# A change to a kernel

A Trainium2 kernel in Tile. Each change is traced through the code before it is run; then its result is given, and at the end why.

## The kernel

This version passes the check below.

~~~python
from contextlib import ExitStack
import concourse.bass as bass
import concourse.tile as tile
from concourse import mybir
from concourse.bass import ds
from concourse.bass_isa import ReduceOp
from concourse.masks import make_identity
from concourse._compat import with_exitstack
F32 = mybir.dt.float32
F16 = mybir.dt.float16
BF16 = mybir.dt.bfloat16
I32 = mybir.dt.int32
U16 = mybir.dt.uint16
U32 = mybir.dt.uint32
AF = mybir.ActivationFunctionType
ALU = mybir.AluOpType
AX = mybir.AxisListType
PSUM = bass.MemoryType.PSUM
BIG = 1.0e30
SLOPE = 0.2
EPS = 1.0e-5
@with_exitstack
def gnn_ffn_kernel(
    ctx: ExitStack,
    tc: tile.TileContext,
    x: bass.AP,
    src: bass.AP,
    dst: bass.AP,
    gW1: bass.AP,
    ga_src1: bass.AP,
    ga_dst1: bass.AP,
    gb1: bass.AP,
    gW2: bass.AP,
    ga_src2: bass.AP,
    ga_dst2: bass.AP,
    gb2: bass.AP,
    Wqkv: bass.AP,
    Wproj: bass.AP,
    Wrouter: bass.AP,
    W1: bass.AP,
    W2: bass.AP,
    ln1_g: bass.AP,
    ln1_b: bass.AP,
    ln2_g: bass.AP,
    ln2_b: bass.AP,
    out: bass.AP,
):
    nc = tc.nc
    N, D = x.shape
    E = src.shape[0]
    P = 128
    T = 125
    NT = N // T
    DC = D // P
    DH = D // 2
    H, HD = 12, 64
    NE = Wrouter.shape[1]
    FF = W1.shape[2]
    FC = FF // P
    SUB = 8
    GE = SUB * P
    NG = -(-E // GE)
    assert NT * T == N and DC * P == D and FC * P == FF and DH <= 512
    BANKS = [(c, min(512, N - c)) for c in range(0, N, 512)]
    NCK = len(BANKS)
    CW = -(-N // NCK)
    CHUNKS = [(c, min(CW, N - c)) for c in range(0, N, CW)]
    const = ctx.enter_context(tc.tile_pool(name="const", bufs=1))
    big = ctx.enter_context(tc.tile_pool(name="big", bufs=1))
    wpool = ctx.enter_context(tc.tile_pool(name="w", bufs=1))
    small = ctx.enter_context(tc.tile_pool(name="small", bufs=3))
    ident = const.tile([P, P], F32, name="ident")
    make_identity(nc, ident)
    eps = const.tile([P, 1], F32, name="eps")
    nc.vector.memset(eps, EPS)
    iota8 = const.tile([T, NE], F32, name="iota8")
    nc.gpsimd.iota(iota8, pattern=[[1, NE]], base=0, channel_multiplier=0,
                   allow_small_or_imprecise_dtypes=True)
    def load_big_weight(w, name):
        t = wpool.tile([P, DC, D], F32, tag="w", name=name)
        nc.sync.dma_start(t, w.rearrange("(c p) f -> p c f", p=P))
        return t
    def ln_stats(row):
        st = small.tile([T, 2, 6], F32, tag="st", name="st")
        for s in range(2):
            nc.vector.bn_stats(st[:, s, :], row[:, s * DH:(s + 1) * DH])
        mv = small.tile([T, 2], F32, tag="mv", name="mv")
        nc.vector.bn_aggr(mv, st.rearrange("p a b -> p (a b)"))
        sd = small.tile([T, 1], F32, tag="sd", name="sd")
        nc.scalar.activation(sd, mv[:, 1:2], AF.Sqrt, bias=eps[:T])
        rstd = small.tile([T, 1], F32, tag="rstd", name="rstd")
        nc.vector.reciprocal(rstd, sd)
        return mv[:, 0:1], rstd
    def ln_apply(o, row, mean, rstd):
        nc.vector.tensor_scalar(o, row, mean, rstd, ALU.subtract, ALU.mult)
    def transpose_rows(psum, row, evict):
        for c0 in range(0, DC, 3):
            pt = psum.tile([P, 4, P], F32, tag="tr", name="ptr")
            for c in range(c0, c0 + 3):
                nc.tensor.transpose(pt[:, c - c0, :T], row[:, c * P:(c + 1) * P], ident[:T, :T])
            evict(c0, 3, pt)
    xs = big.tile([T, NT, D], F32, tag="X", name="xs")
    with tc.tile_pool(name="cnt", bufs=1) as cpool:
        cnt = cpool.tile([T, NT, N], U16, name="cnt")
        with tc.tile_pool(name="edge", bufs=1) as ep, \
                tc.tile_pool(name="onehot", bufs=2) as op, \
                tc.tile_pool(name="eps1", bufs=1, space=PSUM) as eps1, \
                tc.tile_pool(name="eps2", bufs=2, space=PSUM) as eps2:
            rows = {}
            for name, e, pad, eng in (("d", dst, N - 1, nc.sync), ("s", src, -1, nc.scalar)):
                ri = ep.tile([NG, GE], I32, name=f"ri_{name}")
                nc.vector.memset(ri, pad)
                full = E // GE
                eng.dma_start(ri[:full], e[0:full * GE].rearrange("(g e) -> g e", e=GE))
                if full < NG:
                    eng.dma_start(ri[full:NG, 0:E - full * GE],
                                  e[full * GE:E].rearrange("(g e) -> g e", g=1))
                rf = ep.tile([NG, GE], F32, name=f"rf_{name}")
                nc.vector.tensor_copy(rf, ri)
                rows[name] = rf
            for t in range(NT):
                eng = nc.sync if t % 2 == 0 else nc.scalar
                eng.dma_start(xs[:, t, :], x[t * T:(t + 1) * T, :])
            gw = load_big_weight(gW1, "gw1")
            iota = ep.tile([P, N], F16, name="iota")
            nc.gpsimd.iota(iota, pattern=[[1, N]], base=0, channel_multiplier=0,
                           allow_small_or_imprecise_dtypes=True)
            mx = ep.tile([NG, 2], F32, name="mx")
            nc.vector.tensor_reduce(mx[:, 0:1], rows["d"], AX.X, ALU.max)
            nc.vector.tensor_reduce(mx[:, 1:2], rows["d"], AX.X, ALU.min)
            first = ep.tile([NG, NT], F32, name="first")
            nc.gpsimd.iota(first, pattern=[[T, NT]], base=0, channel_multiplier=0,
                           allow_small_or_imprecise_dtypes=True)
            gup = ep.tile([NG, 1], F32, name="gup")
            nc.gpsimd.iota(gup, pattern=[[0, 1]], base=1, channel_multiplier=1,
                           allow_small_or_imprecise_dtypes=True)
            gdn = ep.tile([NG, 1], F32, name="gdn")
            nc.gpsimd.iota(gdn, pattern=[[0, 1]], base=NG, channel_multiplier=-1,
                           allow_small_or_imprecise_dtypes=True)
            ta = ep.tile([NG, NT], F32, name="ta")
            nc.vector.tensor_scalar(ta, first, mx[:, 0:1], None, ALU.is_le)
            tb = ep.tile([NG, NT], F32, name="tb")
            nc.vector.tensor_scalar(tb, first, float(T), mx[:, 1:2], ALU.add, ALU.is_gt)
            nc.vector.tensor_mul(ta, ta, tb)
            span = ep.tile([P, 2, NT], F32, name="span")
            nc.vector.memset(span, 0.0)
            nc.vector.tensor_scalar(span[:NG, 0, :], ta, gdn, None, ALU.mult)
            nc.vector.tensor_scalar(span[:NG, 1, :], ta, gup, None, ALU.mult)
            spanr = ep.tile([P, 2, NT], F32, name="spanr")
            nc.gpsimd.partition_all_reduce(
                spanr.rearrange("p a b -> p (a b)"), span.rearrange("p a b -> p (a b)"), P, ReduceOp.max)
            nc.vector.tensor_scalar(spanr[0:1, 0, :], spanr[0:1, 0, :], -1.0, float(NG), ALU.mult, ALU.add)
            nc.vector.tensor_tensor(spanr[0:1, 0, :], spanr[0:1, 0, :], spanr[0:1, 1, :], ALU.min)
            spani = ep.tile([1, 2, NT], I32, name="spani")
            nc.vector.tensor_copy(spani, spanr[0:1])
            col = {}
            for name in ("d", "s"):
                pe = eps1.tile([P, SUB, NG], F32, tag="pe", name=f"pe_{name}")
                for k in range(SUB):
                    nc.tensor.transpose(pe[:, k, :], rows[name][:, k * P:(k + 1) * P], ident[:NG, :NG])
                ct = ep.tile([P, SUB, NG], F32, name=f"col_{name}")
                nc.vector.tensor_copy(ct, pe)
                col[name] = ct
            nc.vector.memset(cnt, 0)
            for t in range(NT):
                lo = nc.values_load(spani[0:1, 0, t:t + 1], min_val=0, max_val=NG - 1)
                hi = nc.values_load(spani[0:1, 1, t:t + 1], min_val=0, max_val=NG)
                with tc.For_i(lo, hi, 1) as g:
                    ohd = op.tile([P, SUB, T], BF16, tag="ohd", name="ohd")
                    ohs = op.tile([P, SUB, N], BF16, tag="ohs", name="ohs")
                    for k in range(SUB):
                        nc.vector.tensor_scalar(ohd[:, k, :], iota[:, t * T:(t + 1) * T],
                                                col["d"][:, k, ds(g, 1)], None, ALU.is_equal)
                        nc.vector.tensor_scalar(ohs[:, k, :], iota,
                                                col["s"][:, k, ds(g, 1)], None, ALU.is_equal)
                    pc = eps2.tile([T, NCK * 512], F32, tag="pc", name="pc")
                    for k in range(SUB):
                        for c, w in BANKS:
                            nc.tensor.matmul(pc[:, c:c + w], ohd[:, k, :], ohs[:, k, c:c + w],
                                             start=(k == 0), stop=(k == SUB - 1))
                    nc.vector.tensor_tensor(cnt[:, t, :], cnt[:, t, :], pc[:, :N], ALU.add)
            for t in range(NT):
                d = cnt[:, t, t * T:(t + 1) * T]
                nc.vector.tensor_tensor(d, d, ident[:T, :T], ALU.add)
        with tc.tile_pool(name="gwork", bufs=2) as gp, \
                tc.tile_pool(name="gvec", bufs=1) as gv, \
                tc.tile_pool(name="gpo", bufs=2, space=PSUM) as gpo, \
                tc.tile_pool(name="gpt", bufs=3, space=PSUM) as gpt:
            def evict_to(xT, t, func=None):
                def evict(c0, n, pt):
                    o = xT[:, c0:c0 + n, t * T:(t + 1) * T]
                    if func is not None:
                        nc.scalar.activation(o, pt[:, :n, :T], func)
                    elif c0 == 0:
                        nc.scalar.copy(o, pt[:, :n, :T])
                    else:
                        nc.vector.tensor_copy(o, pt[:, :n, :T])
                return evict
            xT = big.tile([P, DC, N], F32, tag="A", name="xnT")
            for t in range(NT):
                mean, rstd = ln_stats(xs[:, t, :])
                xn = gp.tile([T, D], F32, tag="row", name="xn")
                ln_apply(xn, xs[:, t, :], mean, rstd)
                transpose_rows(gpt, xn, evict_to(xT, t))
            def gat_layer(layer, xT, w, a_src, a_dst, b):
                vec = gv.tile([T, 3, D], F32, tag="vec", name=f"vec{layer}")
                for i, a in enumerate((a_src, a_dst, b)):
                    nc.scalar.dma_start(vec[:, i, :], bass.AP(tensor=a.tensor, offset=a.offset,
                                                              ap=[[0, T], [1, D]]))
                h = big.tile([T, NT, D], F32, tag="B", name=f"h{layer}")
                es = gv.tile([T, 2, NT], F32, tag="es", name=f"es{layer}")
                for t in range(NT):
                    po = gpo.tile([T, 2, 512], F32, tag="po", name="ph")
                    for s in range(2):
                        for c in range(DC):
                            nc.tensor.matmul(po[:, s, :DH], xT[:, c, t * T:(t + 1) * T],
                                             w[:, c, s * DH:(s + 1) * DH],
                                             start=(c == 0), stop=(c == DC - 1))
                    nc.scalar.copy(h[:, t, :].rearrange("p (s d) -> p s d", s=2), po[:, :, :DH])
                    for i in range(2):
                        scr = gp.tile([T, D], F32, tag="row", name="scr")
                        nc.vector.scalar_tensor_tensor(scr, h[:, t, :], 1.0, vec[:, i, :],
                                                       op0=ALU.mult, op1=ALU.mult,
                                                       accum_out=es[:, i, t:t + 1])
                esb = gv.tile([T, N], F32, tag="esb", name=f"esb{layer}")
                for t0 in range(0, NT, 4):
                    n = min(4, NT - t0)
                    pt = gpt.tile([P, 4, P], F32, tag="tr", name="pes")
                    for t in range(t0, t0 + n):
                        nc.tensor.transpose(pt[:T, t - t0, :T],
                                            es[:, 0, t:t + 1].to_broadcast([T, T]), ident[:T, :T])
                    nc.scalar.copy(esb[:, t0 * T:(t0 + n) * T].rearrange("p (a b) -> p a b", b=T),
                                   pt[:T, :n, :T])
                for t in range(NT):
                    ed = es[:, 1, t:t + 1]
                    e = gp.tile([T, N], F32, tag="e", name="e", bufs=3)
                    nc.vector.tensor_scalar(e, cnt[:, t, :], 0.0, -BIG, ALU.is_equal, ALU.mult)
                    mx = small.tile([T, 1], F32, tag="mx", name="mx")
                    nc.vector.tensor_tensor_reduce(out=e, in0=e, in1=esb, scale=1.0, scalar=-3.0e38,
                                                   op0=ALU.add, op1=ALU.max, accum_out=mx)
                    nm = small.tile([T, 1], F32, tag="nm", name="nm")
                    nc.vector.tensor_scalar(nm, mx, ed, -1.0, ALU.add, ALU.mult)
                    nc.vector.scalar_tensor_tensor(nm, nm, SLOPE, nm, op0=ALU.mult, op1=ALU.min)
                    nc.scalar.activation(e, e, AF.Identity, bias=ed)
                    nc.vector.scalar_tensor_tensor(e, e, SLOPE, e, op0=ALU.mult, op1=ALU.max)
                    nc.scalar.activation(e, e, AF.Exp, bias=nm)
                    z = small.tile([T, 1], F32, tag="z", name="z")
                    nc.vector.scalar_tensor_tensor(e, e, 1.0, cnt[:, t, :], op0=ALU.mult,
                                                   op1=ALU.mult, accum_out=z)
                    rz = small.tile([T, 1], F32, tag="rz", name="rz")
                    nc.vector.reciprocal(rz, z)
                    wT = gp.tile([T, NT, T], F32, tag="wT", name="wT")
                    for j0 in range(0, NT, 4):
                        n = min(4, NT - j0)
                        pt = gpt.tile([P, 4, P], F32, tag="tr", name="pw")
                        for j in range(j0, j0 + n):
                            nc.tensor.transpose(pt[:T, j - j0, :T], e[:, j * T:(j + 1) * T],
                                                ident[:T, :T])
                        if j0 == 4:
                            nc.vector.tensor_copy(wT[:, j0:j0 + n, :], pt[:T, :n, :T])
                        else:
                            nc.scalar.copy(wT[:, j0:j0 + n, :], pt[:T, :n, :T])
                    po = gpo.tile([T, 2, 512], F32, tag="po", name="pagg")
                    for s in range(2):
                        for j in range(NT):
                            nc.tensor.matmul(po[:, s, :DH], wT[:, j, :], h[:, j, s * DH:(s + 1) * DH],
                                             start=(j == 0), stop=(j == NT - 1))
                    o = gp.tile([T, D], F32, tag="row", name="o")
                    nc.vector.scalar_tensor_tensor(
                        o.rearrange("p (s d) -> p s d", s=2), po[:, :, :DH], rz,
                        vec[:, 2, :].rearrange("p (s d) -> p s d", s=2), op0=ALU.mult, op1=ALU.add)
                    yield t, o
            x1T = None
            for t, o in gat_layer(1, xT, gw, ga_src1, ga_dst1, gb1):
                if t == 0:
                    x1T = big.tile([P, DC, N], F32, tag="A", name="x1T")
                    gw = load_big_weight(gW2, "gw2")
                transpose_rows(gpt, o, evict_to(x1T, t, AF.Relu))
            for t, o in gat_layer(2, x1T, gw, ga_src2, ga_dst2, gb2):
                nc.vector.tensor_add(xs[:, t, :], xs[:, t, :], o)
    lnp = const.tile([P, 4, DC], F32, name="lnp")
    for i, a in enumerate((ln1_g, ln1_b, ln2_g, ln2_b)):
        nc.scalar.dma_start(lnp[:, i, :], a.rearrange("(c p) -> p c", p=P))
    wr = const.tile([P, DC, NE], F32, name="wr")
    nc.scalar.dma_start(wr, Wrouter.rearrange("(c p) e -> p c e", p=P))
    st0 = const.tile([T, 2, NT], F32, name="st0")
    with tc.tile_pool(name="att", bufs=2) as ap, \
            tc.tile_pool(name="att1", bufs=1) as ap1, \
            tc.tile_pool(name="aps", bufs=2, space=PSUM) as aps, \
            tc.tile_pool(name="apt", bufs=2, space=PSUM) as apt:
        def affine(xT, t, i):
            def evict(c0, n, pt):
                for c in range(c0, c0 + n):
                    nc.scalar.activation(xT[:, c, t * T:(t + 1) * T], pt[:, c - c0, :T], AF.Identity,
                                         scale=lnp[:, i, c:c + 1], bias=lnp[:, i + 1, c:c + 1])
            return evict
        wv = wpool.tile([P, DC, D], F32, tag="w", name="wv")
        nc.sync.dma_start(wv, Wqkv[:, 2 * D:3 * D].rearrange("(c p) f -> p c f", p=P))
        yT = big.tile([P, DC, N], F32, tag="A", name="yT")
        for t in range(NT):
            mean, rstd = ln_stats(xs[:, t, :])
            nc.vector.tensor_copy(st0[:, 0, t:t + 1], mean)
            nc.vector.tensor_copy(st0[:, 1, t:t + 1], rstd)
            y = ap.tile([T, D], F32, tag="row", name="y")
            ln_apply(y, xs[:, t, :], mean, rstd)
            mean, rstd = ln_stats(y)
            ln_apply(y, y, mean, rstd)
            transpose_rows(apt, y, affine(yT, t, 0))
        v = big.tile([T, NT, D], F32, tag="B", name="v")
        for t in range(NT):
            for s in range(2):
                pv = apt.tile([P, 512], F32, tag="tr", name="pv")
                for c in range(DC):
                    nc.tensor.matmul(pv[:T, :DH], yT[:, c, t * T:(t + 1) * T],
                                     wv[:, c, s * DH:(s + 1) * DH],
                                     start=(c == 0), stop=(c == DC - 1))
                if s == 0:
                    nc.scalar.copy(v[:, t, s * DH:(s + 1) * DH], pv[:T, :DH])
                else:
                    nc.vector.tensor_copy(v[:, t, s * DH:(s + 1) * DH], pv[:T, :DH])
        wp = load_big_weight(Wproj, "wp")
        aT = ap1.tile([P, DC, N], F32, name="aT")
        QG = 2
        for p in range(DC):
            wqk = ap.tile([P, DC, 2, P], F32, tag="wqk", name="wqk")
            for i in range(2):
                nc.sync.dma_start(wqk[:, :, i, :], Wqkv[:, i * D + p * P:i * D + (p + 1) * P].rearrange(
                    "(c p) f -> p c f", p=P))
            qk = ap.tile([P, 2, N], F32, tag="qk", name="qk")
            for i in range(2):
                for c0, w in CHUNKS:
                    pq = apt.tile([P, 512], F32, tag="tr", name="pq")
                    for c in range(DC):
                        nc.tensor.matmul(pq[:, :w], wqk[:, c, i, :], yT[:, c, c0:c0 + w],
                                         start=(c == 0), stop=(c == DC - 1))
                    if i == 0:
                        nc.scalar.mul(qk[:, i, c0:c0 + w], pq[:, :w], HD ** -0.5)
                    else:
                        nc.vector.tensor_copy(qk[:, i, c0:c0 + w], pq[:, :w])
            for q0 in range(0, NT, QG):
                pTs = []
                for hh in range(2):
                    r = hh * HD
                    pT = ap.tile([T, NT, QG * T], F32, tag="pT", name="pT")
                    pTs.append(pT)
                    for qi in range(QG):
                        q = q0 + qi
                        ps = aps.tile([T, NCK * 512], F32, tag="ps", name="ps")
                        for c0, w in BANKS:
                            nc.tensor.matmul(ps[:, c0:c0 + w], qk[r:r + HD, 0, q * T:(q + 1) * T],
                                             qk[r:r + HD, 1, c0:c0 + w], start=True, stop=True)
                        nm = small.tile([T, 1], F32, tag="nm", name="anm")
                        nc.vector.tensor_reduce(nm, ps[:, :N], AX.X, ALU.max, negate=True)
                        e = ap.tile([T, N], F32, tag="e", name="ae")
                        z = small.tile([T, 1], F32, tag="z", name="az")
                        nc.scalar.activation(e, ps[:, :N], AF.Exp, bias=nm, accum_out=z)
                        rz = small.tile([T, 1], F32, tag="rz", name="arz")
                        nc.vector.reciprocal(rz, z)
                        nc.vector.tensor_scalar(e, e, rz, None, ALU.mult)
                        for j0 in range(0, NT, 4):
                            n = min(4, NT - j0)
                            pt = apt.tile([P, 4, P], F32, tag="tr", name="pp")
                            for j in range(j0, j0 + n):
                                nc.tensor.transpose(pt[:T, j - j0, :T], e[:, j * T:(j + 1) * T],
                                                    ident[:T, :T])
                            o = pT[:, j0:j0 + n, qi * T:(qi + 1) * T]
                            if j0 == 4:
                                nc.vector.tensor_copy(o, pt[:T, :n, :T])
                            else:
                                nc.scalar.copy(o, pt[:T, :n, :T])
                pav = apt.tile([P, 512], F32, tag="tr", name="pav")
                for hh in range(2):
                    hd0 = (2 * p + hh) * HD
                    for j in range(NT):
                        nc.tensor.matmul(pav[hh * HD:(hh + 1) * HD, :QG * T], v[:, j, hd0:hd0 + HD],
                                         pTs[hh][:, j, :], start=(j == 0), stop=(j == NT - 1))
                nc.vector.tensor_copy(aT[:, p, q0 * T:(q0 + QG) * T], pav[:, :QG * T])
        y2 = big.tile([T, NT, D], F32, tag="A", name="y2")
        fT = big.tile([P, DC, N], F32, tag="B", name="fT")
        top = const.tile([T, NT, 8], F32, name="top")
        at = const.tile([T, NT, 8], U32, name="at")
        for t in range(NT):
            ln_apply(y2[:, t, :], xs[:, t, :], st0[:, 0, t:t + 1], st0[:, 1, t:t + 1])
            for s in range(2):
                po = apt.tile([P, 512], F32, tag="tr", name="po")
                for c in range(DC):
                    nc.tensor.matmul(po[:T, :DH], aT[:, c, t * T:(t + 1) * T],
                                     wp[:, c, s * DH:(s + 1) * DH],
                                     start=(c == 0), stop=(c == DC - 1))
                o = y2[:, t, s * DH:(s + 1) * DH]
                nc.vector.tensor_add(o, o, po[:T, :DH])
            mean, rstd = ln_stats(y2[:, t, :])
            yn = ap.tile([T, D], F32, tag="row", name="yn")
            ln_apply(yn, y2[:, t, :], mean, rstd)
            transpose_rows(apt, yn, affine(fT, t, 2))
            pl = apt.tile([P, 512], F32, tag="tr", name="pl")
            for c in range(DC):
                nc.tensor.matmul(pl[:T, :NE], fT[:, c, t * T:(t + 1) * T], wr[:, c, :],
                                 start=(c == 0), stop=(c == DC - 1))
            lg = small.tile([T, NE], F32, tag="lg", name="lg")
            nc.vector.tensor_copy(lg, pl[:T, :NE])
            nc.vector.max(top[:, t, :], lg)
            nc.vector.max_index(at[:, t, :], top[:, t, :], lg)
    with tc.tile_pool(name="moe", bufs=2) as mp, \
            tc.tile_pool(name="gate", bufs=1) as gate, \
            tc.tile_pool(name="mph", bufs=4, space=PSUM) as mph, \
            tc.tile_pool(name="mpo", bufs=2, space=PSUM) as mpo:
        we = gate.tile([T, NT, NE], F32, name="we")
        pr = gate.tile([T, 2, NT], F32, name="pr")
        atf = gate.tile([T, 2, NT], F32, name="atf")
        for i in range(2):
            nc.vector.tensor_copy(atf[:, i, :], at[:, :, i])
        nc.vector.tensor_sub(pr[:, 1, :], top[:, :, 1], top[:, :, 0])
        nc.scalar.activation(pr[:, 1, :], pr[:, 1, :], AF.Exp)
        nc.vector.tensor_scalar_add(pr[:, 0, :], pr[:, 1, :], 1.0)
        nc.vector.reciprocal(pr[:, 0, :], pr[:, 0, :])
        nc.vector.tensor_mul(pr[:, 1, :], pr[:, 1, :], pr[:, 0, :])
        oh = gate.tile([T, 2, NT, NE], F32, name="oh")
        for i in range(2):
            nc.vector.tensor_tensor(oh[:, i], iota8[:, None, :].to_broadcast([T, NT, NE]),
                                    atf[:, i, :, None].to_broadcast([T, NT, NE]), ALU.is_equal)
            nc.vector.tensor_tensor(oh[:, i], oh[:, i],
                                    pr[:, i, :, None].to_broadcast([T, NT, NE]), ALU.mult)
        nc.vector.tensor_add(we, oh[:, 0], oh[:, 1])
        for e in range(NE):
            w1 = mp.tile([P, DC, FF], F32, tag="w1", name="w1")
            nc.sync.dma_start(w1, W1[e].rearrange("(c p) f -> p c f", p=P))
            w2 = mp.tile([P, FC, D], F32, tag="w2", name="w2")
            nc.sync.dma_start(w2, W2[e].rearrange("(c p) f -> p c f", p=P))
            hT = mp.tile([P, FC, N], F32, tag="hT", name="hT")
            for f in range(FC):
                for c0, w in CHUNKS:
                    ph = mph.tile([P, 512], F32, tag="ph", name="phe")
                    for c in range(DC):
                        nc.tensor.matmul(ph[:, :w], w1[:, c, f * P:(f + 1) * P], fT[:, c, c0:c0 + w],
                                         start=(c == 0), stop=(c == DC - 1))
                    nc.scalar.activation(hT[:, f, c0:c0 + w], ph[:, :w], AF.Gelu)
            for t in range(NT):
                po = mpo.tile([T, 2, 512], F32, tag="po", name="poe")
                for s in range(2):
                    for f in range(FC):
                        nc.tensor.matmul(po[:, s, :DH], hT[:, f, t * T:(t + 1) * T],
                                         w2[:, f, s * DH:(s + 1) * DH],
                                         start=(f == 0), stop=(f == FC - 1))
                acc = y2[:, t, :].rearrange("p (s d) -> p s d", s=2)
                nc.vector.scalar_tensor_tensor(acc, po[:, :, :DH], we[:, t, e:e + 1], acc,
                                               op0=ALU.mult, op1=ALU.add)
                if e == NE - 1:
                    nc.vector.tensor_add(y2[:, t, :], y2[:, t, :], xs[:, t, :])
                    nc.sync.dma_start(out[t * T:(t + 1) * T, :], y2[:, t, :])
_INS = ['x', 'src', 'dst', 'L0_gnn_W1', 'L0_gnn_att_src1', 'L0_gnn_att_dst1', 'L0_gnn_b1',
        'L0_gnn_W2', 'L0_gnn_att_src2', 'L0_gnn_att_dst2', 'L0_gnn_b2', 'L0_ffn_Wqkv',
        'L0_ffn_Wproj', 'L0_ffn_Wrouter', 'L0_ffn_W1', 'L0_ffn_W2', 'L0_ffn_ln1_g',
        'L0_ffn_ln1_b', 'L0_ffn_ln2_g', 'L0_ffn_ln2_b']
_OUTS = [((1250, 768), 'float32')]
def kernel(**inputs):
    import numpy as _np
    import concourse.bacc as _bacc
    import concourse.tile as _tile
    from concourse import mybir as _mybir
    from concourse.bass_utils import run_bass_kernel_spmd as _run
    nc = _bacc.Bacc("TRN2", target_bir_lowering=False, num_devices=1)
    arrays, args = {}, []
    for name in _INS:
        a = _np.ascontiguousarray(inputs[name])
        arrays[f"in_{name}_dram"] = a
        args.append(nc.dram_tensor(f"in_{name}_dram", a.shape, _mybir.dt.from_np(a.dtype), kind="ExternalInput").ap())
    for i, (shape, dtype) in enumerate(_OUTS):
        dt = _mybir.dt.from_np(_np.dtype(dtype))
        args.append(nc.dram_tensor(f"out_{i}_dram", shape, dt, kind="ExternalOutput").ap())
    with _tile.TileContext(nc) as tc:
        gnn_ffn_kernel(tc, *args)
    r = _run(nc, [arrays], core_ids=[0])
    got = tuple(r.results[0][f"out_{i}_dram"] for i in range(len(_OUTS)))
    return got[0]
~~~

## The check

Each version is built for the chip and then run in the instruction-level simulator with its race detector on. The run must end, and the outputs must be finite and agree with the reference within bounds. A version can fail by a data race, a semaphore race, a deadlock, NaN or inf, wrong values, a read of memory that it has not written, or a refusal by the build. The simulator fills memory that was never written with NaN and refuses most reads of bytes that still belong to an earlier tile. Tile gives a tile its slot at its first write; tiles of one tag take their slots in the order in which the code first writes them, while other ready work may be reordered; a deadlock over slots is found when the kernel is built.

## Change 1, to the kernel above

~~~diff
--- before.py
+++ after.py
@@ -61,14 +61,22 @@
     GE = SUB * P
     NG = -(-E // GE)
     assert NT * T == N and DC * P == D and FC * P == FF and DH <= 512
+    CAP = 512
+    REG = 10 * P
+    assert REG >= N and CAP % P == 0
     BANKS = [(c, min(512, N - c)) for c in range(0, N, 512)]
     NCK = len(BANKS)
     CW = -(-N // NCK)
     CHUNKS = [(c, min(CW, N - c)) for c in range(0, N, CW)]
     const = ctx.enter_context(tc.tile_pool(name="const", bufs=1))
     big = ctx.enter_context(tc.tile_pool(name="big", bufs=1))
-    wpool = ctx.enter_context(tc.tile_pool(name="w", bufs=1))
     small = ctx.enter_context(tc.tile_pool(name="small", bufs=3))
+    dram = ctx.enter_context(tc.tile_pool(name="dram", bufs=1, space=bass.MemoryType.DRAM))
+    xd = dram.tile([NE * REG, D], F32, name="xd")
+    od = dram.tile([NE * REG, D], F32, name="od")
+    early = ctx.enter_context(ExitStack())
+    ab = early.enter_context(tc.tile_pool(name="ab", bufs=1))
+    wpool = early.enter_context(tc.tile_pool(name="w", bufs=1))
     ident = const.tile([P, P], F32, name="ident")
     make_identity(nc, ident)
     eps = const.tile([P, 1], F32, name="eps")
@@ -122,6 +130,14 @@
                 eng = nc.sync if t % 2 == 0 else nc.scalar
                 eng.dma_start(xs[:, t, :], x[t * T:(t + 1) * T, :])
             gw = load_big_weight(gW1, "gw1")
+            zero = ep.tile([P, D], F32, name="zero")
+            nc.vector.memset(zero, 0.0)
+            for e in range(NE):
+                eng = nc.sync if e % 2 == 0 else nc.scalar
+                eng.dma_start(xd[e * REG:(e + 1) * REG, :].rearrange("(p r) d -> p r d", p=P),
+                              zero[:, None, :].to_broadcast([P, REG // P, D]))
+                eng.dma_start(od[e * REG + CAP:(e + 1) * REG, :].rearrange("(p r) d -> p r d", p=P),
+                              zero[:, None, :].to_broadcast([P, (REG - CAP) // P, D]))
             iota = ep.tile([P, N], F16, name="iota")
             nc.gpsimd.iota(iota, pattern=[[1, N]], base=0, channel_multiplier=0,
                            allow_small_or_imprecise_dtypes=True)
@@ -196,7 +212,7 @@
                     else:
                         nc.vector.tensor_copy(o, pt[:, :n, :T])
                 return evict
-            xT = big.tile([P, DC, N], F32, tag="A", name="xnT")
+            xT = ab.tile([P, DC, N], F32, tag="A", name="xnT")
             for t in range(NT):
                 mean, rstd = ln_stats(xs[:, t, :])
                 xn = gp.tile([T, D], F32, tag="row", name="xn")
@@ -207,7 +223,7 @@
                 for i, a in enumerate((a_src, a_dst, b)):
                     nc.scalar.dma_start(vec[:, i, :], bass.AP(tensor=a.tensor, offset=a.offset,
                                                               ap=[[0, T], [1, D]]))
-                h = big.tile([T, NT, D], F32, tag="B", name=f"h{layer}")
+                h = ab.tile([T, NT, D], F32, tag="B", name=f"h{layer}")
                 es = gv.tile([T, 2, NT], F32, tag="es", name=f"es{layer}")
                 for t in range(NT):
                     po = gpo.tile([T, 2, 512], F32, tag="po", name="ph")
@@ -273,7 +289,7 @@
             x1T = None
             for t, o in gat_layer(1, xT, gw, ga_src1, ga_dst1, gb1):
                 if t == 0:
-                    x1T = big.tile([P, DC, N], F32, tag="A", name="x1T")
+                    x1T = ab.tile([P, DC, N], F32, tag="A", name="x1T")
                     gw = load_big_weight(gW2, "gw2")
                 transpose_rows(gpt, o, evict_to(x1T, t, AF.Relu))
             for t, o in gat_layer(2, x1T, gw, ga_src2, ga_dst2, gb2):
@@ -284,6 +300,9 @@
     wr = const.tile([P, DC, NE], F32, name="wr")
     nc.scalar.dma_start(wr, Wrouter.rearrange("(c p) e -> p c e", p=P))
     st0 = const.tile([T, 2, NT], F32, name="st0")
+    top = const.tile([T, NT, 8], F32, name="top")
+    slot = const.tile([T, NT, 2], I32, name="slot")
+    more = const.tile([1, 1], I32, name="more")
     with tc.tile_pool(name="att", bufs=2) as ap, \
             tc.tile_pool(name="att1", bufs=1) as ap1, \
             tc.tile_pool(name="aps", bufs=2, space=PSUM) as aps, \
@@ -296,7 +315,7 @@
             return evict
         wv = wpool.tile([P, DC, D], F32, tag="w", name="wv")
         nc.sync.dma_start(wv, Wqkv[:, 2 * D:3 * D].rearrange("(c p) f -> p c f", p=P))
-        yT = big.tile([P, DC, N], F32, tag="A", name="yT")
+        yT = ab.tile([P, DC, N], F32, tag="A", name="yT")
         for t in range(NT):
             mean, rstd = ln_stats(xs[:, t, :])
             nc.vector.tensor_copy(st0[:, 0, t:t + 1], mean)
@@ -306,7 +325,7 @@
             mean, rstd = ln_stats(y)
             ln_apply(y, y, mean, rstd)
             transpose_rows(apt, y, affine(yT, t, 0))
-        v = big.tile([T, NT, D], F32, tag="B", name="v")
+        v = ab.tile([T, NT, D], F32, tag="B", name="v")
         for t in range(NT):
             for s in range(2):
                 pv = apt.tile([P, 512], F32, tag="tr", name="pv")
@@ -375,79 +394,168 @@
                         nc.tensor.matmul(pav[hh * HD:(hh + 1) * HD, :QG * T], v[:, j, hd0:hd0 + HD],
                                          pTs[hh][:, j, :], start=(j == 0), stop=(j == NT - 1))
                 nc.vector.tensor_copy(aT[:, p, q0 * T:(q0 + QG) * T], pav[:, :QG * T])
-        y2 = big.tile([T, NT, D], F32, tag="A", name="y2")
-        fT = big.tile([P, DC, N], F32, tag="B", name="fT")
-        top = const.tile([T, NT, 8], F32, name="top")
-        at = const.tile([T, NT, 8], U32, name="at")
+        mats = ap.tile([T, 2, T], F32, tag="e", name="mats")
+        ones, before = mats[:, 0, :], mats[:, 1, :]
+        nc.vector.memset(ones, 1.0)
+        nc.gpsimd.iota(before, pattern=[[1, T]], base=0, channel_multiplier=-1,
+                       allow_small_or_imprecise_dtypes=True)
+        nc.vector.tensor_scalar(before, before, 0.0, None, ALU.is_gt)
+        y2s = ab.tile([T, NT, D], F32, tag="A", name="y2s")
+        fTs = ab.tile([P, DC, N], F32, tag="B", name="fTs")
         for t in range(NT):
-            ln_apply(y2[:, t, :], xs[:, t, :], st0[:, 0, t:t + 1], st0[:, 1, t:t + 1])
+            y2 = y2s[:, t, :]
+            fT = fTs[:, :, t * T:(t + 1) * T]
+            ln_apply(y2, xs[:, t, :], st0[:, 0, t:t + 1], st0[:, 1, t:t + 1])
             for s in range(2):
                 po = apt.tile([P, 512], F32, tag="tr", name="po")
                 for c in range(DC):
                     nc.tensor.matmul(po[:T, :DH], aT[:, c, t * T:(t + 1) * T],
                                      wp[:, c, s * DH:(s + 1) * DH],
                                      start=(c == 0), stop=(c == DC - 1))
-                o = y2[:, t, s * DH:(s + 1) * DH]
+                o = y2[:, s * DH:(s + 1) * DH]
                 nc.vector.tensor_add(o, o, po[:T, :DH])
-            mean, rstd = ln_stats(y2[:, t, :])
+            mean, rstd = ln_stats(y2)
             yn = ap.tile([T, D], F32, tag="row", name="yn")
-            ln_apply(yn, y2[:, t, :], mean, rstd)
-            transpose_rows(apt, yn, affine(fT, t, 2))
+            ln_apply(yn, y2, mean, rstd)
+            nc.vector.tensor_add(xs[:, t, :], xs[:, t, :], y2)
+            transpose_rows(apt, yn, affine(fTs, t, 2))
             pl = apt.tile([P, 512], F32, tag="tr", name="pl")
             for c in range(DC):
-                nc.tensor.matmul(pl[:T, :NE], fT[:, c, t * T:(t + 1) * T], wr[:, c, :],
+                nc.tensor.matmul(pl[:T, :NE], fT[:, c, :], wr[:, c, :],
                                  start=(c == 0), stop=(c == DC - 1))
             lg = small.tile([T, NE], F32, tag="lg", name="lg")
             nc.vector.tensor_copy(lg, pl[:T, :NE])
             nc.vector.max(top[:, t, :], lg)
-            nc.vector.max_index(at[:, t, :], top[:, t, :], lg)
-    with tc.tile_pool(name="moe", bufs=2) as mp, \
+            at = small.tile([T, 8], U32, tag="at", name="at")
+            nc.vector.max_index(at, top[:, t, :], lg)
+            atf = small.tile([T, 2], F32, tag="atf", name="atf")
+            nc.vector.tensor_copy(atf, at[:, 0:2])
+            oh = small.tile([T, 2, NE], F32, tag="oh", name="oh")
+            for i in range(2):
+                nc.vector.tensor_scalar(oh[:, i, :], iota8, atf[:, i:i + 1], None, ALU.is_equal)
+            both = small.tile([T, NE], F32, tag="both", name="both")
+            nc.vector.tensor_add(both, oh[:, 0, :], oh[:, 1, :])
+            pr = apt.tile([P, 512], F32, tag="tr", name="prk")
+            nc.tensor.matmul(pr[:T, :NE], before, both, start=True, stop=(t == 0))
+            if t > 0:
+                nc.tensor.matmul(pr[:T, :NE], ones, seen, start=False, stop=True)
+            new = small.tile([T, NE], F32, tag="seen", name="seen")
+            if t == 0:
+                nc.vector.tensor_copy(new, both)
+            else:
+                nc.vector.tensor_add(new, seen, both)
+            seen = new
+            rank = small.tile([T, 2], F32, tag="rank", name="rank")
+            for i in range(2):
+                nc.vector.scalar_tensor_tensor(oh[:, i, :], oh[:, i, :], 1.0, pr[:T, :NE],
+                                               op0=ALU.mult, op1=ALU.mult, accum_out=rank[:, i:i + 1])
+            nc.vector.scalar_tensor_tensor(rank, atf, float(REG), rank, op0=ALU.mult, op1=ALU.add)
+            nc.vector.tensor_copy(slot[:, t, :], rank)
+            for i in range(2):
+                nc.gpsimd.indirect_dma_start(
+                    out=xd, out_offset=bass.IndirectOffsetOnAxis(ap=slot[:, t, i:i + 1], axis=0),
+                    in_=yn, in_offset=None)
+        pn = apt.tile([P, 512], F32, tag="tr", name="pn")
+        nc.tensor.matmul(pn[:T, :NE], ones, seen, start=True, stop=True)
+        most = small.tile([T, 1], F32, tag="most", name="most")
+        nc.vector.tensor_reduce(most, pn[:T, :NE], AX.X, ALU.max)
+        nc.vector.tensor_scalar(most, most, float(CAP), float(NE), ALU.is_gt, ALU.mult)
+        nc.vector.tensor_copy(more, most[0:1])
+    early.close()
+    with tc.tile_pool(name="moe", bufs=2, reuse_waits="tile") as mp, \
             tc.tile_pool(name="gate", bufs=1) as gate, \
-            tc.tile_pool(name="mph", bufs=4, space=PSUM) as mph, \
+            tc.tile_pool(name="mpt", bufs=2, space=PSUM) as mpt, \
+            tc.tile_pool(name="mph", bufs=2, space=PSUM) as mph, \
             tc.tile_pool(name="mpo", bufs=2, space=PSUM) as mpo:
-        we = gate.tile([T, NT, NE], F32, name="we")
         pr = gate.tile([T, 2, NT], F32, name="pr")
-        atf = gate.tile([T, 2, NT], F32, name="atf")
-        for i in range(2):
-            nc.vector.tensor_copy(atf[:, i, :], at[:, :, i])
         nc.vector.tensor_sub(pr[:, 1, :], top[:, :, 1], top[:, :, 0])
         nc.scalar.activation(pr[:, 1, :], pr[:, 1, :], AF.Exp)
         nc.vector.tensor_scalar_add(pr[:, 0, :], pr[:, 1, :], 1.0)
         nc.vector.reciprocal(pr[:, 0, :], pr[:, 0, :])
         nc.vector.tensor_mul(pr[:, 1, :], pr[:, 1, :], pr[:, 0, :])
-        oh = gate.tile([T, 2, NT, NE], F32, name="oh")
-        for i in range(2):
-            nc.vector.tensor_tensor(oh[:, i], iota8[:, None, :].to_broadcast([T, NT, NE]),
-                                    atf[:, i, :, None].to_broadcast([T, NT, NE]), ALU.is_equal)
-            nc.vector.tensor_tensor(oh[:, i], oh[:, i],
-                                    pr[:, i, :, None].to_broadcast([T, NT, NE]), ALU.mult)
-        nc.vector.tensor_add(we, oh[:, 0], oh[:, 1])
+        def load(w1s, w2s, rows, n):
+            w1 = mp.tile([P, DC, FF], F32, tag="w1", name="w1")
+            nc.sync.dma_start(w1, w1s)
+            w2 = mp.tile([P, FC, D], F32, tag="w2", name="w2")
+            nc.sync.dma_start(w2, w2s)
+            return w1, w2
+        def fetch(rows, n):
+            xr = mp.tile([P, CAP // P, D], F32, tag="xr", name="xr")
+            nc.sync.dma_start(xr[:, :n, :], rows.rearrange("(s p) d -> p s d", p=P))
+            return xr
+        def turn(xr, n):
+            xT = mp.tile([P, DC, CAP], F32, tag="xT", name="xT")
+            for c in range(DC):
+                pt = mpt.tile([P, 512], F32, tag="pt", name="pt")
+                for s in range(n):
+                    nc.tensor.transpose(pt[:, s * P:(s + 1) * P], xr[:, s, c * P:(c + 1) * P], ident)
+                if c % 2 == 0:
+                    nc.scalar.activation(xT[:, c, :n * P], pt[:, :n * P], AF.Identity,
+                                         scale=lnp[:, 2, c:c + 1], bias=lnp[:, 3, c:c + 1])
+                else:
+                    nc.vector.tensor_scalar(xT[:, c, :n * P], pt[:, :n * P], lnp[:, 2, c:c + 1],
+                                            lnp[:, 3, c:c + 1], ALU.mult, ALU.add)
+            return xT
+        def first(w1, xT, n):
+            hT = mp.tile([P, FC, CAP], F32, tag="hT", name="hT")
+            for f in range(FC):
+                ph = mph.tile([P, 512], F32, tag="ph", name="phe")
+                for c in range(DC):
+                    nc.tensor.matmul(ph[:, :n * P], w1[:, c, f * P:(f + 1) * P], xT[:, c, :n * P],
+                                     start=(c == 0), stop=(c == DC - 1))
+                nc.scalar.activation(hT[:, f, :n * P], ph[:, :n * P], AF.Gelu)
+            return hT
+        def second(w2, hT, n, rows):
+            ot = mp.tile([P, CAP // P, D], F32, tag="ot", name="ot")
+            for s in range(n):
+                po = mpo.tile([P, 2, 512], F32, tag="po", name="poe")
+                for d in range(2):
+                    for f in range(FC):
+                        nc.tensor.matmul(po[:, d, :DH], hT[:, f, s * P:(s + 1) * P],
+                                         w2[:, f, d * DH:(d + 1) * DH],
+                                         start=(f == 0), stop=(f == FC - 1))
+                o = ot[:, s, :].rearrange("p (s d) -> p s d", s=2)
+                if s % 2 == 0:
+                    nc.vector.tensor_copy(o, po[:, :, :DH])
+                else:
+                    nc.scalar.copy(o, po[:, :, :DH])
+            nc.scalar.dma_start(rows.rearrange("(s p) d -> p s d", p=P), ot[:, :n, :])
+        NS = CAP // P
+        def weights(e):
+            return load(W1[e].rearrange("(c p) f -> p c f", p=P), W2[e].rearrange("(c p) f -> p c f", p=P),
+                        None, None)
+        w = weights(0)
+        xr = fetch(xd[0:CAP, :], NS)
+        xT = turn(xr, NS)
         for e in range(NE):
+            w1, w2 = w
+            hT = first(w1, xT, NS)
+            if e + 1 < NE:
+                w = weights(e + 1)
+                xr = fetch(xd[(e + 1) * REG:(e + 1) * REG + CAP, :], NS)
+                xT = turn(xr, NS)
+            second(w2, hT, NS, od[e * REG:e * REG + CAP, :])
+        over = nc.values_load(more[0:1, 0:1], min_val=0, max_val=NE)
+        with tc.For_i(0, over, 1) as e:
             w1 = mp.tile([P, DC, FF], F32, tag="w1", name="w1")
-            nc.sync.dma_start(w1, W1[e].rearrange("(c p) f -> p c f", p=P))
+            nc.sync.dma_start(w1, W1[ds(e, 1)].rearrange("o (c p) f -> p (o c) f", p=P))
             w2 = mp.tile([P, FC, D], F32, tag="w2", name="w2")
-            nc.sync.dma_start(w2, W2[e].rearrange("(c p) f -> p c f", p=P))
-            hT = mp.tile([P, FC, N], F32, tag="hT", name="hT")
-            for f in range(FC):
-                for c0, w in CHUNKS:
-                    ph = mph.tile([P, 512], F32, tag="ph", name="phe")
-                    for c in range(DC):
-                        nc.tensor.matmul(ph[:, :w], w1[:, c, f * P:(f + 1) * P], fT[:, c, c0:c0 + w],
-                                         start=(c == 0), stop=(c == DC - 1))
-                    nc.scalar.activation(hT[:, f, c0:c0 + w], ph[:, :w], AF.Gelu)
-            for t in range(NT):
-                po = mpo.tile([T, 2, 512], F32, tag="po", name="poe")
-                for s in range(2):
-                    for f in range(FC):
-                        nc.tensor.matmul(po[:, s, :DH], hT[:, f, t * T:(t + 1) * T],
-                                         w2[:, f, s * DH:(s + 1) * DH],
-                                         start=(f == 0), stop=(f == FC - 1))
-                acc = y2[:, t, :].rearrange("p (s d) -> p s d", s=2)
-                nc.vector.scalar_tensor_tensor(acc, po[:, :, :DH], we[:, t, e:e + 1], acc,
+            nc.sync.dma_start(w2, W2[ds(e, 1)].rearrange("o (c p) f -> p (o c) f", p=P))
+            for r0 in range(CAP, REG, CAP):
+                n = min(NS, (REG - r0) // P)
+                xr = fetch(xd[ds(e * REG + r0, n * P), :], n)
+                xT = turn(xr, n)
+                hT = first(w1, xT, n)
+                second(w2, hT, n, od[ds(e * REG + r0, n * P), :])
+        for t in range(NT):
+            for i in range(2):
+                r = mp.tile([T, D], F32, tag="back", name="back", bufs=4)
+                nc.gpsimd.indirect_dma_start(
+                    out=r, out_offset=None, in_=od,
+                    in_offset=bass.IndirectOffsetOnAxis(ap=slot[:, t, i:i + 1], axis=0))
+                nc.vector.scalar_tensor_tensor(xs[:, t, :], r, pr[:, i, t:t + 1], xs[:, t, :],
                                                op0=ALU.mult, op1=ALU.add)
-                if e == NE - 1:
-                    nc.vector.tensor_add(y2[:, t, :], y2[:, t, :], xs[:, t, :])
-                    nc.sync.dma_start(out[t * T:(t + 1) * T, :], y2[:, t, :])
+            nc.sync.dma_start(out[t * T:(t + 1) * T, :], xs[:, t, :])
 _INS = ['x', 'src', 'dst', 'L0_gnn_W1', 'L0_gnn_att_src1', 'L0_gnn_att_dst1', 'L0_gnn_b1',
         'L0_gnn_W2', 'L0_gnn_att_src2', 'L0_gnn_att_dst2', 'L0_gnn_b2', 'L0_ffn_Wqkv',
         'L0_ffn_Wproj', 'L0_ffn_Wrouter', 'L0_ffn_W1', 'L0_ffn_W2', 'L0_ffn_ln1_g',
~~~

### Trace

1. Inventory, in diff order.
   - CAP=512, REG=1280. DRAM tiles `xd` and `od`, [NE*1280, 768]. `wpool` and a new pool `ab` (tags A, B) go on the stack `early`.
   - `zero` [128,768] in `ep` is stored over all of `xd` and over `od` rows from CAP on in each region.
   - `xnT`, `h`, `x1T`, `yT`, `v` move from `big` to `ab`.
   - `top`, `slot`, `more` go to `const`; `at` leaves it.
   - `mats` takes tag "e" of `ap`. `y2s`/`fTs` take A/B. The residual is added into `xs` early. Ranks are computed and rows scattered to `xd`.
   - `early.close()`, then new MoE pools, a static expert loop, an overflow `For_i`, and a gather from `od`.

2. Are the pools closed in stack order? The order is const, big, small, dram, ab, w, then the phase pools. At `early.close()` the att pools have exited, so w and ab are on top. The final unwind finds `early` empty. Later code reads neither `wp`, `y2s` nor `fTs`: the output comes from `xs`, which stays in `big`.

3. Space in the att phase, in bytes per partition.
   - X, A, B and w: 3*30720 + 18432 = 110592.
   - `ap`: row 6144, wqk 12288, qk 20000, pT 20000, e 10000 = 68432. `aT` is 30000. Sum 209024.
   - `const`, with 8 experts and each tile rounded to 32 bytes: 512+32+32+96+192+96+320+96+32 = 1408.
   - `small`: old tags 320*3 = 960; new at, atf, oh, both, seen, rank, most 256*3 = 768.
   - Total 212160; rounding qk, pT, e and aT adds about 128, giving 212288. The Trainium skill (SBUF page) gives 224 KiB less 16 KiB, about 208 KiB. About 500 bytes remain: tight but inside. `mats` needs 1000 bytes in a 5000-byte slot.

4. Space in the other phases. Edge: 110592 + 25000 cnt + 16384 index rows + 2500 iota + 44000 one-hots + 3072 zero = 201548, plus about 3136 const and small, leaving about 8 KB for the NG-sized tiles. E is not printed, so that last term cannot be formed; `col` costs 64 bytes per group. MoE: the old pools held 22288 bytes per FC unit beside 110592, so FC was at most 4. At FC=4 the new pool is 24576 each for w1, w2, xr, xT, ot, plus hT 16384 and back 12288 = 151552; with X 30720 this is 182272. It fits.

5. PSUM. att: ps 3 banks*2 + tr 2 = 8, and `prk`/`pn` reuse tag "tr". MoE: 2 + 2 + 2*2 = 8. Each matmul group stays in one bank of 512 fp32.

6. Is the rank right? `before` is the iota value m-k compared with > 0, so entry [k,m] is 1 for k<m. As lhsT it gives out[m] = the sum over earlier tokens of the tile. At t=0 the group is start and stop together. At t=1 a second matmul adds the all-ones sum of `seen`. At t=9 `seen` covers tiles 0..8. Then `new = seen + both`, with three slots, and only the previous one is live. `accum_out` picks the rank for the chosen expert, then REG*expert is added. The largest slot is 7*1280+1249 = 10209, below 10240. Both experts of a token are distinct, so no two rows share a slot. The scalar_tensor_tensor reads one PSUM input, `pr`.

7. Are scatter, clearing and fetch ordered? `zero` goes out on sync/scalar; the scatters go out on gpsimd. The DMA page says queues give no order. `xd` is a tile of a DRAM pool, so writer-after-writer and reader-after-writer edges come from the access history; the indirect access is handed the entire `xd`. `yn` alternates over two slots, and its release depends on both scatters. `zero` lives in `ep`, whose release likewise waits for its readers.

8. Does any read meet unwritten DRAM? `xd` is cleared completely: 128*10 rows per region. `od` rows 512..1279 are cleared (128*6), and rows 0..511 are written by `second` with n=4 for every expert. Unused `xd` rows hold 0, become `ln2_b` after the affine, and stay finite.

9. Value chain. `yn` is scattered before the affine; `turn` applies lnp 2 and 3, by activation or tensor_scalar. Fetch puts row s*128+p at partition p, block s; the transpose makes it column s*128+p; `second` uses that slice as lhsT and stores with the same mapping. `xs + y2` is formed after `ln_apply(y2, xs...)` and after y2 is finished. The final loop adds pr[i]*r, equal to the old sum.

10. Slot order in the static loop. For e=0: `first` uses w(0), xT(0); then w(1), xr(1), xT(1) are loaded; then `second` uses w2(0). For e=1 loading w(2) needs slot 0, whose readers `first(0)` and `second(0)` were already written. At e=7 no load occurs. `hT` and `ot` have two slots each. No cycle appears.

11. Overflow loop. `more` is 0 or NE, so all regions are run or none. The trips are r0=512 with n=4 and r0=1024 with n=2; the last slice ends at 7*1280+1024+256 = 10240, in bounds. In `W1[ds(e,1)]` with "(o c)", the stride of o is D*FF = DC*(P*FF), so the merge is contiguous; the same holds for W2. If a count exceeded 512, its rows from 512 on are computed here before the gather. `values_load` reads an I32 cell written by VectorE, as typed for `spani`.

12. Names. `first` is rebound as a function after the tile of that name is dead; `e`, `w`, `pr` are rebound after use. `weights` passes four arguments to a four-argument `load`. `reuse_waits="tile"` is a builder option whose meaning the printed lines do not show.

13. Gather. `r` has four slots; each indirect read takes `od` completely, so it follows the stores and the loop. The index column `slot[:, t, i:i+1]` is a [125,1] I32 written before the scatter.

14. Forecast. No fault is established. The riskiest new access is the data-dependent traffic through `xd`, closed by the DRAM tile's tracked history and by the full clearing; the remaining risk lies in the few hundred spare bytes of the att phase and in the unseen pool option. A pass is expected.

Verdict before the run: it passes the check (chance of passing: 75 in 100).

### Result

The version passed the check. It also gave the right result on a Trainium2 chip.

## Why change 1 passed

A near version produced NaN or inf:

~~~text
NonfiniteError: xd_66 has 109824 nan elements, 27.9296875%
~~~

From that version to this one:

~~~diff
--- before.py
+++ after.py
@@ -131,4 +131,12 @@
                 eng.dma_start(xs[:, t, :], x[t * T:(t + 1) * T, :])
             gw = load_big_weight(gW1, "gw1")
+            zero = ep.tile([P, D], F32, name="zero")
+            nc.vector.memset(zero, 0.0)
+            for e in range(NE):
+                eng = nc.sync if e % 2 == 0 else nc.scalar
+                eng.dma_start(xd[e * REG:(e + 1) * REG, :].rearrange("(p r) d -> p r d", p=P),
+                              zero[:, None, :].to_broadcast([P, REG // P, D]))
+                eng.dma_start(od[e * REG + CAP:(e + 1) * REG, :].rearrange("(p r) d -> p r d", p=P),
+                              zero[:, None, :].to_broadcast([P, (REG - CAP) // P, D]))
             iota = ep.tile([P, N], F16, name="iota")
             nc.gpsimd.iota(iota, pattern=[[1, N]], base=0, channel_multiplier=0,
~~~

The easiest place to break is the static expert loop. It reads 512 rows of a region whatever the expert's token count: `xr = fetch(xd[(e + 1) * REG:(e + 1) * REG + CAP, :], NS)`. The scatter writes only one row per routed token, so in the block of an expert with fewer than 512 tokens the rows past its count have no writer except the added clear, `eng.dma_start(xd[e * REG:(e + 1) * REG, :]...` from `zero`, which covers all 128*10 rows.

The message ties to this. 109824 NaN elements at 27.9296875% means 393216 elements, which is 512*768, one fetched block. 109824/768 is 143 rows, so that expert received 369 tokens and 143 rows had no writer. The near version differs only by the clearing lines. The message names `xd_66`; the reading instruction is likely a `fetch` in the static loop.

The deciding rule comes from the check's terms: memory never written holds NaN. With the clear, unused rows are 0, pass the affine as `ln2_b` and stay finite.

The second store clears `od` rows from CAP on. Slots reach those rows only when an expert exceeds 512, and then the `For_i` writes them first. The message does not show what that store prevents. What the near version would do on a chip is not run.

The trace in hindsight. Step 8 decided it: it counted 128*10 cleared rows per `xd` region and found that unused rows hold 0, which is what the near version lacks. Step 7 rested on the DRAM tile's tracked history for the order of clear, scatter and fetch, and step 12 left `reuse_waits="tile"` open because its meaning is not printed. The pass settles for the check that the build accepts that option and the att-phase space, counted at 212288 bytes of about 208 KiB, and that its race detector found no unordered access. Step 4's edge total lacked the term for E; the build's acceptance closes it. Whether the overflow loop ran a trip on these inputs is not shown.

To carry over. When a change scatters a data-dependent number of rows into a DRAM buffer and then reads fixed-size blocks of it, check that every row of the block has a writer before the read, including rows that no token reaches.
